# A change to a kernel

A Trainium2 kernel in Tile for eight cores. Each change is traced through the code before it is run; then its result is given, and at the end why.

## The inputs

From the reference program:

~~~python
kernel_name = 'mk_adaln_d1_jaxref_r8_443441'
~~~

The reference program's inputs, by name, type and shape, before any split over the cores:

~~~text
L0_attn_hidden_states: bfloat16 [8, 512, 128]
L0_attn_Wq: bfloat16 [128, 1024]
L0_attn_Wk: bfloat16 [128, 1024]
L0_attn_Wv: bfloat16 [128, 1024]
L0_attn_Wo: bfloat16 [1024, 128]
L0_attn_rel_bias: bfloat16 [32, 16]
L0_ffn_Wg: bfloat16 [8, 128]
L0_ffn_W1: bfloat16 [8, 352, 128]
L0_ffn_W2: bfloat16 [8, 352, 128]
L0_ffn_W3: bfloat16 [8, 128, 352]
L0_c: bfloat16 [8, 128]
L0_wmod: bfloat16 [128, 768]
~~~

## The kernel

This version passes the check below.

~~~python
import ml_dtypes
import numpy as np
from concourse import mybir
import concourse.bass as bass
F = mybir.dt.float32
FR = mybir.dt.float32r
BF = mybir.dt.bfloat16
U32 = mybir.dt.uint32
A = mybir.AluOpType
AF = mybir.ActivationFunctionType
AX = mybir.AxisListType
S, D, H, DK, E, HID = 512, 128, 16, 64, 8, 352
NB, MAXD = 32, 128
SHIFT = 20.0
NEARW = 474
H0 = (0, 128, 224)
GL = 601
RL = 1023
def input_shard_spec():
    ax = ("core_a", "core_b", "hbm")
    return {"L0_attn_hidden_states": (ax, None, None), "L0_c": (ax, None)}
def _bucket(rp):
    rp = np.asarray(rp)
    nb = NB // 2
    ret = (rp > 0).astype(np.int32) * nb
    a = np.abs(rp)
    me = nb // 2
    f = np.maximum(a, 1).astype(np.float32)
    large = me + (np.log(f / np.float32(me)) / np.float32(np.log(MAXD / me)) * np.float32(nb - me)).astype(np.int32)
    large = np.minimum(large, nb - 1)
    return ret + np.where(a < me, a, large)
def _consts():
    n = np.arange(GL)
    oh = np.zeros((NB, GL), np.float32)
    oh[_bucket(383 - n), n] += 1.0
    oh[15] -= 1.0
    dl = np.zeros((NB, 128), np.float32)
    dl[31] += 1.0
    dl[15] -= 1.0
    rel = np.concatenate([oh, dl], 1)
    sel = np.zeros((E, E, 128), np.float32)
    for e in range(E):
        sel[e, e] = 1.0
    return rel, sel.reshape(E, E * 128), np.eye(128, dtype=np.float32)
EBW = {
    0: {0: (0, 218), 1: (0, 256), 2: (0, 256), 3: None},
    1: {0: None, 1: (0, 90), 2: (0, 218), 3: (0, 256)},
}
def kernel(tc, ins, outs):
    nc = tc.nc
    rel_np, sel_np, eye_np = _consts()
    rel_d = nc.inline_tensor(rel_np.astype(ml_dtypes.bfloat16), name="c_rel")
    eye_d = nc.inline_tensor(eye_np, name="c_eye")
    rel2 = np.zeros((NB, RL), np.float32)
    rel2[_bucket(S - 1 - np.arange(RL)), np.arange(RL)] = 1.0
    rel2_d = nc.inline_tensor(rel2, name="c_rel2")
    bex = nc.dram_tensor("bias_rows", [8, 2, 128, RL - 127], F)
    rscr = nc.dram_tensor("r_scratch", [H, RL], F)
    gscr = nc.dram_tensor("g_scratch", [H, GL], F)
    x_in, c_in = ins["L0_attn_hidden_states"], ins["L0_c"]
    PE, ACT, DVE, POOL = (
        mybir.EngineType.PE,
        mybir.EngineType.Activation,
        mybir.EngineType.DVE,
        mybir.EngineType.Pool,
    )
    with tc.sbuf_pool(name="sb", bufs=1) as sb, tc.sbuf_pool(name="wk", bufs=1) as wk, tc.sbuf_pool(
        name="nz", bufs=2
    ) as nz, tc.sbuf_pool(name="fw", bufs=3) as fw, tc.psum_pool(
        name="ps", bufs=1
    ) as ps, tc.sbuf_pool(name="ebp", bufs=3) as ebp, tc.sbuf_pool(name="pp", bufs=5) as pp:
        SP = mybir.EngineType.SP
        EVERY = {PE, ACT, DVE, POOL, SP}
        pro = tc.manual_schedule(engines=EVERY)
        pro.__enter__()
        c_b = sb.tile([128, 1], BF, name="c_b")
        nc.scalar.dma_start(c_b[:], c_in[0:1, :].rearrange("o d -> d o"))
        x_b = sb.tile([128, 4, 128], BF, name="x_b")
        nc.sync.dma_start(x_b[:].rearrange("p (h c) d -> p h c d", h=2), x_in[0].rearrange("(h p c) d -> p h c d", h=2, c=2))
        wmod_b = sb.tile([128, 768], BF, name="wmod_b")
        nc.scalar.dma_start(wmod_b[:], ins["L0_wmod"][:, :])
        nc.scalar.preload_act_table_set("natural_log_exp_and_others")
        eye = sb.tile([128, 128], F, name="eye")
        nc.sync.dma_start(eye[:], eye_d[:, :])
        relc = sb.tile([NB, GL + 128], BF, name="relc")
        nc.gpsimd.dma_start(relc[:], rel_d[:, :])
        rb_b = sb.tile([NB, H], BF, name="rb_b")
        nc.gpsimd.dma_start(rb_b[:], ins["L0_attn_rel_bias"][:, :])
        wq = sb.tile([128, 1024], BF, name="wq")
        nc.sync.dma_start(wq[:], ins["L0_attn_Wq"][:, :])
        wkk = sb.tile([128, 1024], BF, name="wkk")
        nc.sync.dma_start(wkk[:], ins["L0_attn_Wk"][:, :])
        wv = sb.tile([128, 1024], FR, name="wv")
        warm = sb.tile([128, S], BF, name="warm")
        nc.vector.memset(warm[:], 0.0)
        shiftc = sb.tile([128, 1], F, name="shiftc")
        nc.vector.memset(shiftc[:], -SHIFT)
        epsc = sb.tile([128, 1], F, name="epsc")
        nc.vector.memset(epsc[:], 1e-5)
        nhalf = sb.tile([128, 2], F, name="nhalf")
        nc.vector.memset(nhalf[:], -0.5)
        addc = sb.tile([128, 4], F, name="addc")
        nc.vector.memset(addc[:, 0:4:2], 0.0)
        nc.vector.memset(addc[:, 1:4:2], 1.0)
        vt = sb.tile([128, 4, 8, 3, 64], FR, name="vt")
        nc.gpsimd.memset(vt[:, :, :, 1, :].bitcast(F), 1.0)
        iot = sb.tile([128, 2, E], F, name="iot")
        modv = sb.tile([128, 4], F, name="modv")
        gB = sb.tile([128, 128], F, name="gB")
        gB0 = sb.tile([128, 128], F, name="gB0")
        clow = sb.tile([128, H], F, name="clow")
        ot = sb.tile([128, 8, S], FR, name="ot")
        x2 = sb.tile([128, 4, 128], F, name="x2")
        def gtile(shape, name, dt=F):
            return ps.tile(shape, dt, name=name, tag="g", bufs=3)
        def htile(h, shape, name):
            return ps.tile(shape, F, name=name, tag="m") if h else gtile(shape, name)
        wps = ps.tile([128, S], F, name="wps", tag="m")
        def warmup(n):
            for _ in range(n):
                nc.tensor.matmul(wps[:], warm[:, 0:128], warm[:], start=True, stop=True)
        def filler(n, t=None):
            t = t or ps.tile([128, S], F, name="fil", tag="m")
            for _ in range(n):
                nc.tensor.matmul(t[:], warm[:, 0:128], warm[:], start=True, stop=True)
        ec = wk.tile([128, 2], F, name="ec")
        nc.scalar.activation(ec[:, 0:1], c_b[:], AF.Exp, scale=-1.0)
        nc.vector.tensor_scalar(ec[:, 1:2], ec[:, 0:1], 1.0, None, op0=A.add)
        nc.vector.reciprocal(ec[:, 1:2], ec[:, 1:2])
        sc = wk.tile([128, 1], F, name="sc")
        nc.gpsimd.tensor_tensor(sc[:], c_b[:], ec[:, 1:2], op=A.mult)
        scp = wk.tile([128, 2], BF, name="scp")
        nc.gpsimd.tensor_copy(scp[:, 0:1], sc[:])
        nc.gpsimd.tensor_tensor(scp[:, 1:2], sc[:], scp[:, 0:1], op=A.subtract)
        nc.gpsimd.dma_start(wv[:, 0:512], ins["L0_attn_Wv"][:, 0:512])
        st = wk.tile([128, 4, 6], F, name="st")
        mv = wk.tile([128, 4, 2], F, name="mv")
        rs = wk.tile([128, 4], F, name="rs")
        rstd = wk.tile([128, 4], F, name="rstd")
        for h in range(2):
            cs = slice(2 * h, 2 * h + 2)
            for c in (2 * h, 2 * h + 1):
                nc.vector.bn_stats(st[:, c, :], x_b[:, c, :])
            for c in (2 * h, 2 * h + 1):
                nc.vector.bn_aggr(mv[:, c, :], st[:, c, :])
            nc.scalar.activation(rs[:, cs], mv[:, cs, 1], AF.Ln, bias=epsc[:, 0:1])
            nc.scalar.activation(rstd[:, cs], rs[:, cs], AF.Exp, scale=-0.5)
        xh = wk.tile([128, 4, 128], F, name="xh", tag="xh")
        mp = gtile([128, 512], "mp")
        def mod_vectors():
            warmup(9)
            for n, i in enumerate((0, 1, 3, 4)):
                for k in range(2):
                    nc.tensor.matmul(
                        mp[:, n : n + 1], wmod_b[:, i * 128 : (i + 1) * 128], scp[:, k : k + 1], start=(k == 0), stop=(k == 1)
                    )
            warmup(2)
            nc.vector.tensor_tensor(modv[:], mp[:, 0:4], addc[:], op=A.add)
        for c in range(4):
            if c == 2:
                mod_vectors()
            nc.vector.tensor_scalar(
                xh[:, c, :], x_b[:, c, :], mv[:, c, 0:1], rstd[:, c : c + 1], op0=A.subtract, op1=A.mult
            )
        rb = wk.tile([NB, H], F, name="rb")
        gsb = wk.tile([H, GL], F, name="gsb")
        halves = ((0, 301), (301, GL))
        h32 = wk.tile([128, S], F, name="h32", tag="h32")
        hh = sb.tile([128, S], BF, name="hh")
        hl = sb.tile([128, S], BF, name="hl")
        hhr = sb.tile([128, S], BF, name="hhr")
        hlr = sb.tile([128, S], BF, name="hlr")
        hr = sb.tile([128, S], FR, name="hr")
        gps = [gtile([H, 301], "gps"), None]
        for h in range(2):
            hT = gtile([128, 256], "hT")
            for c in range(2):
                nc.tensor.transpose(hT[:, c * 128 : c * 128 + 128], xh[:, 2 * h + c, :], eye[:])
            lo, hi = halves[h]
            if h:
                gps[1] = gtile([H, 301], "gps")
            nc.tensor.matmul(gps[h][:, 0 : hi - lo], rb_b[:], relc[:, lo:hi], start=True, stop=True)
            cols = slice(h * 256, h * 256 + 256)
            nc.scalar.activation(
                h32[:, cols].rearrange("d (p c) -> d c p", c=2),
                hT[:].rearrange("d (c p) -> d c p", c=2),
                AF.Identity,
                bias=modv[:, 0:1],
                scale=modv[:, 1:2],
            )
            nc.vector.tensor_copy(hh[:, cols], h32[:, cols])
            nc.vector.tensor_tensor(hl[:, cols], h32[:, cols], hh[:, cols], op=A.subtract)
        warmup(3)
        for h, (lo, hi) in enumerate(halves):
            nc.scalar.activation(gsb[:, lo:hi], gps[h][:, 0 : hi - lo], AF.Exp)
        nc.sync.dma_start(gscr[:, :], gsb[:])
        nc.gpsimd.tensor_copy(hhr[:], hh[:, ::-1])
        nc.vector.tensor_copy(hlr[:], hl[:, ::-1])
        nc.gpsimd.tensor_copy(hr[:], h32[:, ::-1])
        nc.gpsimd.dma_start(wv[:, 512:1024], ins["L0_attn_Wv"][:, 512:1024])
        nc.vector.tensor_copy(rb[:], rb_b[:])
        for e in range(E):
            nc.gpsimd.memset(iot[:, :, e], float(e))
        vtc = sb.tile([128, 2, 8, 2, 64], FR, name="vtc")
        def low_table():
            mp2 = htile(1, [128, H], "mp2")
            nc.tensor.matmul(mp2[:], relc[:, GL : GL + 128], rb_b[:], start=True, stop=True)
            nc.scalar.activation(clow[:], mp2[:], AF.Exp)
            for a in range(2):
                nc.gpsimd.tensor_copy(
                    vtc[:, a, :, 1 - a, :],
                    clow[:].rearrange("p (i a) -> p a i", a=2)[:, a, :].unsqueeze(2).to_broadcast([128, 8, 64]),
                )
        gaT = sb.tile([128, 1], F, name="gaT")
        scB = wk.tile([128, 2, 128], BF, name="scB", tag="scB")
        def gate_rows():
            for k in range(2):
                nc.gpsimd.tensor_copy(scB[:, k, :], scp[:, k : k + 1].to_broadcast([128, 128]))
        def gate_vectors():
            mp3 = gtile([128, 129], "mp3")
            for k in range(2):
                nc.tensor.matmul(
                    mp3[:, 0:128], scB[:, k, :], wmod_b[:, 5 * 128 : 6 * 128], start=(k == 0), stop=(k == 1), skip_group_check=True
                )
            for k in range(2):
                nc.tensor.matmul(
                    mp3[:, 128:129], wmod_b[:, 2 * 128 : 3 * 128], scp[:, k : k + 1], start=False, stop=(k == 1), skip_group_check=True
                )
            sg2 = wk.tile([128, 129], F, name="sg2")
            nc.vector.tensor_scalar(sg2[:], mp3[:], 0.0, 2.0, op0=A.is_ge, op1=A.mult)
            gn_ = wk.tile([128, 129], F, name="gn_")
            nc.vector.tensor_scalar(gn_[:], mp3[:], -1.0, 0.25, op0=A.mult, op1=A.max)
            nc.vector.tensor_tensor(gn_[:], gn_[:], mp3[:], op=A.max)
            nc.vector.scalar_tensor_tensor(gB[:], sg2[:, 0:128], -1.0, gn_[:, 0:128], op0=A.add, op1=A.mult)
            nc.vector.scalar_tensor_tensor(gaT[:], sg2[:, 128:129], -1.0, gn_[:, 128:129], op0=A.add, op1=A.mult)
        def load_eb(i):
            t = ebp.tile([128, 2, NEARW], F, name="eb")
            g0 = gscr[2 * i : 2 * i + 2, :]
            nc.sync.dma_start(t[:], bass.AP(tensor=g0.tensor, offset=g0.offset, ap=[[1, 128], [GL, 2], [1, NEARW]]))
            return t
        wg_b = sb.tile([E, 128], BF, name="wg_b")
        w3t = sb.tile([128, 3, E, 128], BF, name="w3t")
        w1t = sb.tile([128, E * HID], BF, name="w1t")
        w2t = sb.tile([128, E * HID], BF, name="w2t")
        wo_r = sb.tile([128, 8, 128], FR, name="wo_r")
        wgf = wk.tile([E, 128], F, name="wgf")
        sel8 = wk.tile([8, 4, 2, 64], FR, name="sel8", tag="h32")
        zr = wk.tile([8, 2, 64], F, name="zr")
        def late_loads(n):
            if n == 2:
                nc.sync.dma_start(wg_b[:], ins["L0_ffn_Wg"][:, :])
            if n == 4:
                for u, h0 in enumerate(H0):
                    nc.sync.dma_start_transpose(
                        w3t[:, u, :, :].rearrange("p e d -> p (e d)"),
                        ins["L0_ffn_W3"].rearrange("e d h -> (e d) h")[:, h0 : h0 + 128],
                    )
            if n == 1:
                nc.sync.dma_start_transpose(w1t[:, 0 : E * HID], ins["L0_ffn_W1"].rearrange("e h d -> (e h) d"))
            if n == 3:
                nc.sync.dma_start_transpose(w2t[:, 0 : E * HID], ins["L0_ffn_W2"].rearrange("e h d -> (e h) d"))
        def late_prep(n):
            if n == 2:
                gate_rows()
            if n == 3:
                nc.gpsimd.dma_start(wo_r[:], ins["L0_attn_Wo"].rearrange("(c p) d -> p c d", p=128))
                nc.gpsimd.tensor_copy(wgf[:], wg_b[:])
                nc.gpsimd.memset(onec[:], 1.0)
            if n == 8:
                nc.gpsimd.tensor_copy(gB0[:], gB[:])
                nc.gpsimd.memset(gB0[0 : H0[1] + 128 - H0[2], :], 0.0)
            if n == 12:
                for a in range(2):
                    nc.gpsimd.tensor_copy(
                        sel8[:, :, a, :], eye[0:8, a * 4 : a * 4 + 4].unsqueeze(2).to_broadcast([8, 4, 64])
                    )
        qk_hi = sb.tile([128, 8, 2, S], BF, name="qk_hi")
        qk_lo = sb.tile([128, 8, 2, S], BF, name="qk_lo")
        NQ = S // 2
        def proj_qk(i):
            for m, (w, hs_) in enumerate(((wq, (hh, hl)), (wkk, (hhr, hlr)))):
                pj = gtile([128, S], "prj") if i else psa.tile([128, S], F, name="prj0", tag="sp", bufs=2)
                for n in range(2):
                    nc.tensor.matmul(pj[:], w[:, i * 128 : (i + 1) * 128], hs_[n][:], start=(n == 0), stop=(n == 1))
                nc.scalar.copy(qk_hi[:, i, m, :], pj[:])
                nc.vector.tensor_tensor(qk_lo[:, i, m, :], pj[:], qk_hi[:, i, m, :], op=A.subtract)
        def proj_v(j, half):
            pj = htile(j == 3 and half == 0, [128, S], "prv")
            rev = slice((3 - j) * 128, (4 - j) * 128)
            nc.tensor.matmul(pj[:], hr[:, rev], wv[:, half * 512 : (half + 1) * 512], start=True, stop=True)
            srcv = pj[:].rearrange("p (h u d) -> p h u d", u=2, d=64)
            dst = vt[:, j, half * 4 : half * 4 + 4, 0:3:2, :]
            if j % 2:
                nc.vector.tensor_copy(dst, srcv)
            else:
                nc.scalar.copy(dst, srcv)
            if j == 3:
                hs_ = slice(half * 4, half * 4 + 4)
                for a in range(2):
                    nc.gpsimd.tensor_tensor(
                        vtc[:, a, hs_, a, :],
                        vt[:, 3, hs_, 2 * a, :].bitcast(F),
                        clow[:].rearrange("p (i a) -> p a i", a=2)[:, a, hs_].unsqueeze(2).to_broadcast([128, 4, 64]),
                        op=A.mult,
                    )
        Ps, pvt, ozt = {}, {}, {}
        later = []
        JU = {0: ((0, 1), (2, 3)), 1: ((1, 2), (3, 0))}
        def scores(s, u):
            h, i = s
            q0 = h * NQ
            sp = psa.tile([128, 2, 2, NQ], F, name="sp", tag="sp", bufs=2)
            P = pp.tile([128, 2, 2, NQ], FR, name="P")
            for g, j in enumerate(JU[h][u]):
                for n, (kk, qq) in enumerate(((qk_hi, qk_hi), (qk_lo, qk_hi), (qk_hi, qk_lo))):
                    for a in range(2):
                        r = slice(a * 64, a * 64 + 64)
                        nc.tensor.matmul(
                            sp[:, a, g, :],
                            kk[r, i, 1, (3 - j) * 128 : (4 - j) * 128],
                            qq[r, i, 0, q0 : q0 + NQ],
                            start=(n == 0 and g == 0),
                            stop=(n == 2),
                            skip_group_check=True,
                        )
            nc.scalar.activation(P[:], sp[:], AF.Exp, bias=shiftc[:, 0:1], scale=0.25)
            for g, j in enumerate(JU[h][u]):
                if EBW[h][j]:
                    w = EBW[h][j][1]
                    m0 = q0 - 128 * j + 256
                    args = (P[:, :, g, 0:w], P[:, :, g, 0:w].bitcast(F), ebs[s][:, :, m0 : m0 + w])
                    if (h, j) in ((0, 1), (1, 3)) or (s, j) == ((1, 7), 2):
                        later.append((u, args))
                    else:
                        nc.gpsimd.tensor_tensor(*args, op=A.mult)
            Ps[s, u] = P
        def late_mults(us=(0, 1)):
            for u, args in later:
                if u in us:
                    nc.vector.tensor_tensor(*args, op=A.mult)
            later[:] = [x for x in later if x[0] not in us]
        def pv(s):
            h, i = s
            t = gtile([128, 2, NQ], "pv") if slot_no(s) % 2 and slot_no(s) >= 5 else ps.tile([128, 2, NQ], F, name="pv", tag="m")
            for u in range(2):
                P = Ps.pop((s, u))
                for g, j in enumerate(JU[h][u]):
                    for a in range(2):
                        nc.tensor.matmul(
                            t[:, a, :],
                            (vtc[:, a, i, :, :] if (h, j) == (0, 3) else vt[:, j, i, a : a + 2, :]).rearrange("p u d -> p (u d)"),
                            P[:, a, g, :],
                            start=(u == 0 and g == 0 and a == 0),
                            stop=(u == 1 and g == 1),
                            skip_group_check=True,
                        )
            pvt[s] = t
        def slot_no(s):
            return s[0] * 8 + s[1]
        def evac(s):
            t = pvt.pop(s)
            k = slot_no(s)
            if k % 2 == 0:
                ozt[k // 2] = nz.tile([128, 2, 2, NQ], F, name="oz", bufs=2)
            oz = ozt[k // 2]
            if k == 15:
                nc.scalar.copy(oz[:, k % 2], t[:])
            else:
                nc.vector.tensor_copy(oz[:, k % 2], t[:])
            for dst in ("zr", "zc") if k >= 14 else ("zc",):
                for a in range(2):
                    z = 64 - a * 64
                    row = oz[z : z + 1, k % 2, a, :].rearrange("o (x y) -> o x y", x=4)
                    if dst == "zr":
                        nc.sync.dma_start(zr[a * 4 : a * 4 + 4, k - 14, :], row)
                    else:
                        nc.sync.dma_start(zc[k * 8 + a * 4 : k * 8 + a * 4 + 4, :], row)
        zris = []
        def recip(k):
            if not zris:
                zris.append(wk.tile([8, 2, 64], FR, name="zri", tag="scB"))
            zri = zris[0]
            with nc.allow_low_precision(reason="fp32r matmul operand"):
                nc.vector.reciprocal(zri[:, k - 14, :], zr[:, k - 14, :])
        def spread(k):
            rz = ps.tile([128, 4, NQ // 4], F, name="rz", tag="m")
            for x in range(4):
                nc.tensor.matmul(
                    rz[:, x, :],
                    sel8[:, x, :, :].rearrange("p a d -> p (a d)"),
                    zris[0][:, k - 14, :],
                    start=(x == 0),
                    stop=True,
                    skip_group_check=True,
                )
            inv = rz[:].rearrange("p x y -> p (x y)")
            if k == 15:
                norm_scale(k, inv)
            else:
                rs14 = nz.tile([128, 2, NQ], F, name="lnz", bufs=2)
                nc.scalar.copy(rs14[:, 0, :], inv)
                norm_scale(k, rs14[:, 0, :], nc.gpsimd)
        def norm_scale(k, rz, eng=None):
            h, i = SL[k]
            oz = ozt[k // 2]
            for a in range(2):
                r = slice(a * 64, a * 64 + 64)
                (eng or nc.vector).tensor_tensor(
                    ot[r, i, h * NQ : (h + 1) * NQ].rearrange("k (c p) -> k p c", c=2),
                    oz[r, k % 2, a, :].rearrange("k (p c) -> k p c", c=2),
                    rz[r, :].rearrange("k (p c) -> k p c", c=2),
                    op=A.mult,
                )
        lnzs = {}
        def norm_ln(k):
            oz = ozt[k // 2]
            lnz = nz.tile([128, 2, NQ], F, name="lnz", bufs=2)
            for a in range(2):
                o, z = a * 64, 64 - a * 64
                nc.scalar.activation(lnz[o : o + 64, :, :], oz[z : z + 64, :, a, :], AF.Ln)
            lnzs[k] = lnz
        def norm_exp(k):
            nc.scalar.activation(lnzs[k][:], lnzs[k][:], AF.Exp, scale=-1.0)
        def norm_pair_scale(k):
            for j in range(2):
                norm_scale(k + j, lnzs[k][:, j, :])
        zc = sb.tile([128, NQ // 4], F, name="zc")
        okz = sb.tile([128, 1], F, name="okz")
        okb = sb.tile([H, 1], F, name="okb")
        onec = sb.tile([128, 1], F, name="onec")
        flag = sb.tile([1, 1], mybir.dt.int32, name="flag")
        def in_range(ok, src, lo, hi, shape, name, tag):
            g1 = wk.tile(shape, F, name=name, tag=tag)
            nc.vector.tensor_scalar(g1[:], src[:], lo, None, op0=A.is_ge)
            nc.vector.scalar_tensor_tensor(g1[:], src[:], hi, g1[:], op0=A.is_le, op1=A.mult)
            nc.vector.tensor_reduce(ok[:], g1[:], axis=AX.X, op=A.min)
        def bias_check():
            in_range(okb, gsb, float(np.exp(-30.0)), float(np.exp(30.0)), [H, GL], "gbs", "xh")
        def z_check():
            in_range(okz, zc, 2.0**-60, 2.0**60, [128, NQ // 4], "gzs", "gzs")
        def z_count():
            t = htile(1, [1, 1], "cnt")
            nc.tensor.matmul(t[:], okz[:], onec[:], start=True, stop=False)
            nc.tensor.matmul(t[:], okb[:], onec[0:H, :], start=False, stop=True)
            nc.vector.tensor_scalar(flag[:], t[:], 128.0 + H - 0.5, None, op0=A.is_lt)
        aos = {}
        def wo_part(h, lo, hi):
            if lo == 0:
                aos[h] = gtile([128, NQ], "ao")
            ao = aos[h]
            for i in range(lo, hi):
                nc.tensor.matmul(ao[:], wo_r[:, i, :], ot[:, i, h * NQ : (h + 1) * NQ], start=(i == 0), stop=(i == 7))
        def wo_done(h):
            ao = aos[h]
            aoT = nz.tile([128, NQ], F, name="tmp", tag="tmp")
            if h:
                nc.scalar.activation(aoT[:], ao[:], AF.Identity, scale=gaT[:, 0:1])
            else:
                nc.vector.tensor_scalar(aoT[:], ao[:], gaT[:, 0:1], None, op0=A.mult)
            aos[h] = aoT
        def wo_mm(h):
            wo_part(h, 0, 8)
            wo_done(h)
        h2f = sb.tile([128, S], F, name="h2f")
        h2b = sb.tile([128, S], BF, name="h2b")
        wgT = wk.tile([128, E], F, name="wgT")
        def wg_prep():
            t = gtile([128, E], "wgp")
            nc.tensor.transpose(t[:], wgf[:], eye[0:E, 0:E])
            nc.vector.tensor_copy(wgT[:], t[:])
        xh2s, lns = {}, {}
        wts = sb.tile([128, 4, E], F, name="wts")
        def ln2_a(h):
            aoT = aos.pop(h)
            cs = slice(2 * h, 2 * h + 2)
            at = htile(h, [128, 2, 128], "at")
            for c in range(2):
                nc.tensor.transpose(at[:, c, :], aoT[:, c * 128 : (c + 1) * 128], eye[:])
            nc.vector.tensor_tensor(x2[:, cs, :], at[:], x_b[:, cs, :], op=A.add)
            st = nz.tile([128, 2, 6], F, name="st2")
            for c in range(2):
                nc.vector.bn_stats(st[:, c, :], x2[:, 2 * h + c, :])
            lns[h] = st
        def ln2_s(h):
            st = lns[h]
            mv = nz.tile([128, 2, 2], F, name="mv2")
            for c in range(2):
                nc.vector.bn_aggr(mv[:, c, :], st[:, c, :])
            rs = nz.tile([128, 2], F, name="rs2")
            nc.vector.tensor_scalar(rs[:], mv[:, :, 1], 1e-5, None, op0=A.add)
            rstd = nz.tile([128, 2], F, name="rstd2")
            lns[h] = (mv, rs, rstd)
        def ln2_r(h, act=False):
            mv, rs, rstd = lns[h]
            if act:
                nc.scalar.activation(rs[:], rs[:], AF.Ln)
                nc.scalar.activation(rstd[:], rs[:], AF.Exp, scale=-0.5)
            else:
                nc.gpsimd.tensor_tensor(rstd[:], rs[:], nhalf[:], op=A.pow)
        def ln2_x(h):
            mv, rs, rstd = lns.pop(h)
            xh2 = nz.tile([128, 2, 128], F, name="xh2", bufs=1)
            for c in range(2):
                nc.vector.tensor_scalar(
                    xh2[:, c, :], x2[:, 2 * h + c, :], mv[:, c, 0:1], rstd[:, c : c + 1], op0=A.subtract, op1=A.mult
                )
            xh2s[h] = xh2
        def ln2_b(h):
            xh2 = xh2s.pop(h)
            t = htile(h, [128, NQ], "hT2")
            for c in range(2):
                nc.tensor.transpose(t[:, c * 128 : (c + 1) * 128], xh2[:, c, :], eye[:])
            hs_ = slice(h * NQ, (h + 1) * NQ)
            if h:
                for dst in (h2b, h2f):
                    nc.scalar.activation(dst[:, hs_], t[:], AF.Identity, bias=modv[:, 2:3], scale=modv[:, 3:4])
            else:
                nc.vector.tensor_scalar(h2f[:, hs_], t[:], modv[:, 3:4], modv[:, 2:3], op0=A.mult, op1=A.add)
                nc.vector.tensor_copy(h2b[:, hs_], h2f[:, hs_])
        rts, rbs = {}, {}
        def router_a(h):
            t = gtile([128, 2, E], "scp2")
            for c in range(2):
                nc.tensor.matmul(
                    t[:, c, :], h2f[:, h * NQ + c * 128 : h * NQ + (c + 1) * 128], wgT[:], start=True, stop=True
                )
            rts[h] = t
        def router_b(h):
            t = rts.pop(h)
            scs = nz.tile([128, 2, E], F, name="scs")
            nc.vector.tensor_copy(scs[:], t[:])
            m8 = nz.tile([128, 2, 8], F, name="m8")
            i8 = nz.tile([128, 2, 8], U32, name="i8")
            for c in range(2):
                nc.vector.max(m8[:, c, :], scs[:, c, :])
            for c in range(2):
                nc.vector.max_index(i8[:, c, :], m8[:, c, :], scs[:, c, :])
            rbs[h] = (scs, i8)
        def router_c(h):
            scs, i8 = rbs.pop(h)
            idf = nz.tile([128, 2, 2], F, name="idf")
            nc.gpsimd.tensor_copy(idf[:], i8[:, :, 0:2])
            mk0 = nz.tile([128, 2, E], F, name="mk0")
            mk1 = nz.tile([128, 2, E], F, name="mk1")
            nc.vector.tensor_tensor(mk0[:], iot[:], idf[:, :, 0:1].to_broadcast([128, 2, E]), op=A.is_equal)
            nc.vector.tensor_tensor(mk1[:], iot[:], idf[:, :, 1:2].to_broadcast([128, 2, E]), op=A.is_equal)
            mk = nz.tile([128, 2, E], F, name="mk")
            nc.gpsimd.tensor_tensor(mk[:], mk0[:], mk1[:], op=A.add)
            nc.gpsimd.tensor_tensor(wts[:, 2 * h : 2 * h + 2, :], mk[:], scs[:], op=A.mult)
        chunks = [(e, u, h0) for e in range(E) for u, h0 in enumerate(H0)]
        sgs, acts, ys = {}, {}, {}
        def gate(h, k):
            fine = (h, k) == (1, 11)
            gt = pf.tile([128, 2, NQ], F, name="gt", tag="gt", bufs=2)
            for n in range(2):
                e, u, h0 = chunks[2 * k + n]
                col = e * HID + h0
                nc.tensor.matmul(
                    gt[:, n, :], w1t[:, col : col + 128], h2b[:, h * NQ : (h + 1) * NQ], start=True, stop=True, skip_group_check=True
                )
            sg = fw.tile([128, 2, NQ], BF, name="sg")
            for n in range(2) if fine else ():
                nc.scalar.activation(sg[:, n, :], gt[:, n, :], AF.Silu)
            if not fine:
                nc.scalar.activation(sg[:], gt[:], AF.Silu)
            sgs[h, k] = sg
        def upm(h, k):
            ut = pf.tile([128, 2, NQ], F, name="ut", tag="ut", bufs=2)
            for n in range(2):
                e, u, h0 = chunks[2 * k + n]
                col = e * HID + h0
                nc.tensor.matmul(
                    ut[:, n, :], w2t[:, col : col + 128], h2b[:, h * NQ : (h + 1) * NQ], start=True, stop=True, skip_group_check=True
                )
            act = fw.tile([128, 2, NQ], BF, name="act")
            sg = sgs.pop((h, k))
            if (h, k) == (1, 11):
                for n in range(2):
                    nc.vector.tensor_tensor(act[:, n, :], ut[:, n, :], sg[:, n, :], op=A.mult)
            else:
                nc.vector.tensor_tensor(act[:], ut[:], sg[:], op=A.mult)
            acts[h, k] = act
        def ymm(h, k):
            act = acts.pop((h, k))
            for n in range(2):
                e, u, h0 = chunks[2 * k + n]
                if u == 0:
                    ys[h] = gtile([128, 2, 128], "y")
                y = ys[h]
                for c in range(2):
                    nc.tensor.matmul(
                        y[:, c, :],
                        act[:, n, c * 128 : (c + 1) * 128],
                        w3t[:, u, e, :],
                        start=(u == 0 and c == 0),
                        stop=(u == 2),
                        skip_group_check=True,
                    )
                if u == 2:
                    combine(h, e, y)
        def combine(h, e, y):
            wt = wts[:, 2 * h : 2 * h + 2, :]
            xs = x2[:, 2 * h : 2 * h + 2, :]
            if e >= E - 2 or (h == 1 and e == 3):
                for c in range(2):
                    nc.vector.scalar_tensor_tensor(
                        mine[:, h, c, :] if e == E - 1 else xs[:, c, :],
                        y[:, c, :],
                        wt[:, c, e : e + 1],
                        xs[:, c, :],
                        op0=A.mult,
                        op1=A.add,
                    )
            else:
                yw = fw.tile([128, 2, 128], F, name="yw")
                for c in range(2):
                    nc.scalar.activation(yw[:, c, :], y[:, c, :], AF.Identity, scale=wt[:, c, e : e + 1])
                nc.gpsimd.tensor_tensor(xs, xs, yw[:], op=A.add)
        def w3_group(u):
            w = w3t[:, u, :, :]
            g = gB0 if u == 2 else gB
            nc.vector.tensor_tensor(w, w, g[:].unsqueeze(1).to_broadcast([128, E, 128]), op=A.mult)
        def slow_attention():
            rt = pp.tile([128, 2, 2, NQ], FR, name="P")
            oh2 = rt[0:NB, :, :, :].rearrange("p a b c -> p (a b c)").bitcast(F)[:, 0:RL]
            nc.sync.dma_start(oh2, rel2_d[:, :])
            gt2 = pp.tile([128, 2, 2, NQ], FR, name="P")
            tb = gt2[0:H, :, :, :].rearrange("p a b c -> p (a b c)").bitcast(F)[:, 0:RL]
            for lo, hi in ((0, 512), (512, RL)):
                t = gtile([H, 512], "rtab")
                nc.tensor.matmul(t[:, 0 : hi - lo], rb[:], oh2[:, lo:hi], start=True, stop=True)
                nc.vector.tensor_copy(tb[:, lo:hi], t[:, 0 : hi - lo])
            nc.sync.dma_start(rscr[:, :], tb)
            r0 = rscr[0:1, :]
            nc.sync.dma_start(
                bex.rearrange("i a p n -> p (i a) n"),
                bass.AP(tensor=r0.tensor, offset=r0.offset, ap=[[1, 128], [RL, H], [1, RL - 127]]),
            )
            with tc.For_i(0, 8, 1) as i:
                vs_t = pp.tile([128, 4, 1, 3, 64], FR, name="P")
                nc.vector.tensor_copy(vs_t[:], vt[:, :, bass.ds(i, 1), :, :].bitcast(F))
                qs_t = pp.tile([128, 2, 1, 2, S], BF, name="P")
                nc.vector.tensor_copy(qs_t[:, 0], qk_hi[:, bass.ds(i, 1), :, :])
                nc.vector.tensor_copy(qs_t[:, 1], qk_lo[:, bass.ds(i, 1), :, :])
                for a in range(2):
                    for c in range(4):
                        slow_block(i, a, c, vs_t, qs_t)
        def slow_block(i, a, c, vs_t, qs_t):
            r = slice(a * 64, a * 64 + 64)
            bt = pp.tile([128, 2, 2, NQ], FR, name="P")
            bias = bt[:, 0, :, :].rearrange("p a b -> p (a b)").bitcast(F)
            sc_t = bt[:, 1, :, :].rearrange("p a b -> p (a b)").bitcast(F)
            pt_t = pp.tile([128, 2, 2, NQ], FR, name="P")
            pT = pt_t[:, 0, :, :].rearrange("p a b -> p (a b)")
            d = bass.ds(i, 1)
            nc.sync.dma_start(bias, bex[d, a, :, 128 * c : 128 * c + S].rearrange("o p n -> (o p) n"))
            t = gtile([128, S], "ssc")
            for n, (kk, qq) in enumerate(((0, 0), (1, 0), (0, 1))):
                nc.tensor.matmul(
                    t[:],
                    qs_t[r, qq, 0, 0, c * 128 : (c + 1) * 128],
                    qs_t[r, kk, 0, 1, :],
                    start=(n == 0),
                    stop=(n == 2),
                )
            nc.vector.scalar_tensor_tensor(sc_t, t[:], 0.25, bias, op0=A.mult, op1=A.add)
            mx = nz.tile([128, 4], F, name="smx")
            nc.vector.tensor_reduce(mx[:, 0:1], sc_t, axis=AX.X, op=A.max)
            nc.vector.tensor_scalar(mx[:, 1:2], mx[:, 0:1], -1.0, None, op0=A.mult)
            nc.scalar.activation(bias, sc_t, AF.Exp, bias=mx[:, 1:2])
            nc.vector.tensor_reduce(mx[:, 2:3], bias, axis=AX.X, op=A.add)
            nc.vector.reciprocal(mx[:, 3:4], mx[:, 2:3])
            nc.vector.tensor_scalar(bias, bias, mx[:, 3:4], None, op0=A.mult)
            tt = gtile([128, 4, 128], "spt")
            for n in range(4):
                nc.tensor.transpose(tt[:, n, :], bias[:, n * 128 : (n + 1) * 128], eye[:])
            nc.vector.tensor_copy(pT, tt[:].rearrange("p a b -> p (a b)"))
            o = gtile([128, 128], "spo")
            for n in range(4):
                nc.tensor.matmul(
                    o[:],
                    vs_t[:, 3 - n, 0, a : a + 2, :].rearrange("p u d -> p (u d)"),
                    pT[:, n * 128 : (n + 1) * 128],
                    start=(n == 0),
                    stop=(n == 3),
                )
            h, lo = c // 2, (c % 2) * 64
            nc.vector.tensor_copy(
                ot[r, d, h * NQ : (h + 1) * NQ].rearrange("k o (c p) -> k (o p) c", c=2)[:, lo : lo + 64, :],
                o[r, :].rearrange("k (p c) -> k p c", c=2),
            )
        mine = sb.tile([128, 2, 2, 128], BF, name="mine")
        def ffn_step(h, k):
            if k + 2 < 12:
                gate(h, k + 2)
                upm(h, k + 2)
            elif (h, k) == (0, 10):
                gate(1, 0)
                upm(1, 0)
            ymm(h, k)
        def slow_ffn():
            with tc.For_i(0, E, 1) as e:
                y = gtile([128, 2, 128], "sy")
                for u, h0 in enumerate(H0):
                    t = pf.tile([128, 2, NQ], F, name="sgt", tag="gt", bufs=2)
                    for n, w in enumerate((w1t, w2t)):
                        nc.tensor.matmul(
                            t[:, n, :],
                            w[:, bass.ds(e * HID + h0, 128)],
                            h2b[:, 0:NQ],
                            start=True,
                            stop=True,
                            skip_group_check=True,
                        )
                    sg = pp.tile([128, 2, NQ], BF, name="P")
                    nc.scalar.activation(sg[:, 0, :], t[:, 0, :], AF.Silu)
                    act = pp.tile([128, 2, NQ], BF, name="P")
                    nc.vector.tensor_tensor(act[:, 0, :], t[:, 1, :], sg[:, 0, :], op=A.mult)
                    for c in range(2):
                        nc.tensor.matmul(
                            y[:, c, :],
                            act[:, 0, c * 128 : (c + 1) * 128],
                            w3t[:, u, bass.ds(e, 1), :].rearrange("p o n -> p (o n)"),
                            start=(u == 0 and c == 0),
                            stop=(u == 2),
                            skip_group_check=True,
                        )
                for c in range(2):
                    nc.vector.scalar_tensor_tensor(
                        x2[:, c, :], y[:, c, :], wts[:, c, bass.ds(e, 1)], x2[:, c, :], op0=A.mult, op1=A.add
                    )
            nc.vector.tensor_copy(mine[:, 0, :, :], x2[:, 0:2, :])
            for k in range(1):
                sg = pp.tile([128, 2, NQ], BF, name="P")
                for n, w in enumerate((w1t, w2t)):
                    t = pf.tile([128, 2, NQ], F, name="sgt", tag="gt", bufs=2)
                    for j in range(2):
                        e, u, h0 = chunks[2 * k + j]
                        nc.tensor.matmul(
                            t[:, j, :], w[:, e * HID + h0 : e * HID + h0 + 128], h2b[:, NQ:], start=True, stop=True, skip_group_check=True
                        )
                    if n == 0:
                        nc.scalar.activation(sg[:], t[:], AF.Silu)
                    else:
                        nc.vector.tensor_tensor(acts[1, k][:], t[:], sg[:], op=A.mult)
        every = [sb.tile([128, 8, 256], BF, name=f"every{h}") for h in range(2)]
        def exchange(h, parts):
            w = 128 // parts
            rows = [slice(i * w, (i + 1) * w) for i in range(parts)]
            with tc.collective(
                replica_groups=[list(range(8))], shared_outs=[every[h][r] for r in rows], sems=parts
            ) as cc:
                for r, recv in zip(rows, cc.sems):
                    cc.remote_dma_broadcast_einops(
                        every[h][r],
                        mine[r, h, :, :].rearrange("p c d -> p (c d)"),
                        remote_sem=recv,
                        repeat="R p f -> S p R f",
                    )
                for n, (r, recv) in enumerate(zip(rows, cc.sems)):
                    cc.wait_inc(recv, 16, acquire=[every[h][r]])
                    (nc.scalar if n % 2 else nc.sync).dma_start(
                        outs[0][:, h * NQ + 2 * r.start : h * NQ + 2 * r.stop, :].rearrange(
                            "r (p c) d -> p r (c d)", c=2
                        ),
                        every[h][r],
                    )
        pro.__exit__(None, None, None)
        SL = [(h, i) for h in range(2) for i in range(8)]
        psa_cm = tc.psum_pool(name="psa", bufs=1)
        psa = psa_cm.__enter__()
        ebs = {}
        dums = wk.tile([128, 1], F, name="dums")
        with tc.manual_schedule(engines={PE, ACT, POOL, SP}):
            ebs[0, 0] = load_eb(0)
            ebs[0, 1] = load_eb(1)
            proj_qk(0)
            low_table()
            for j in range(4):
                proj_v(j, 0)
            proj_qk(1)
            dve = tc.manual_schedule(engines={DVE})
            dve.__enter__()
            for n in range(16):
                s = SL[n]
                if n + 2 < 16:
                    ebs[SL[n + 2]] = load_eb(SL[n + 2][1])
                late_loads(n)
                if n == 15:
                    norm_ln(12)
                    norm_exp(12)
                scores(s, 0)
                scores(s, 1)
                if n == 15:
                    nc.scalar.activation(dums[:], shiftc[:], AF.Silu)
                if n < 6:
                    proj_qk(n + 2)
                if 1 <= n < 5:
                    proj_v(n - 1, 1)
                if n >= 1:
                    pv(SL[n - 1])
                    if n == 15:
                        router_a(0)
                        filler(6, gtile([128, S], "fil"))
                    if n == 5:
                        late_mults()
                    evac(SL[n - 1])
                    if n == 15:
                        late_mults((0,))
                        late_mults()
                        router_b(0)
                        router_c(0)
                late_prep(n)
                late_mults()
                if n == 14:
                    ln2_b(0)
                if 3 <= n < 14 and n % 2:
                    norm_ln(n - 3)
                if 4 <= n < 15 and n % 2 == 0:
                    norm_exp(n - 4)
                    norm_pair_scale(n - 4)
                if n == 2:
                    bias_check()
                if n == 5:
                    gate_vectors()
                if n in (7, 10, 11):
                    w3_group((7, 10, 11).index(n))
                if n == 9:
                    wg_prep()
                if n == 11:
                    wo_mm(0)
                if n == 12:
                    ln2_a(0)
                    ln2_s(0)
                if n == 13:
                    ln2_r(0, True)
                    ln2_x(0)
            psa_cm.__exit__(None, None, None)
            pf_cm = tc.psum_pool(name="pf", bufs=1)
            pf = pf_cm.__enter__()
            for m in range(2):
                gate(0, m)
            for m in range(2):
                upm(0, m)
            pv(SL[15])
            recip(14)
            evac(SL[15])
            for j in range(2):
                norm_scale(12 + j, lnzs[12][:, j, :], nc.gpsimd)
            for k in range(12):
                if k == 2:
                    recip(15)
                ffn_step(0, k)
                if k == 0:
                    wo_part(1, 0, 4)
                if k == 1:
                    spread(14)
                if k == 2:
                    wo_part(1, 4, 6)
                    spread(15)
                if k == 4:
                    wo_part(1, 6, 8)
                    wo_done(1)
                if k == 5:
                    ln2_a(1)
                    ln2_s(1)
                    ln2_r(1)
                if k == 6:
                    filler(1)
                    ln2_x(1)
                if k == 8:
                    ln2_b(1)
                    z_check()
                if k == 10:
                    z_count()
            filler(4, gtile([128, S], "fil"))
            unsafe = nc.values_load(flag[0:1, 0:1], min_val=0, max_val=1)
            dve.__exit__(None, None, None)
            with tc.If(unsafe > 0):
                slow_attention()
                for h in range(2):
                    wo_mm(h)
                    ln2_a(h)
                    ln2_s(h)
                    ln2_r(h)
                    ln2_x(h)
                    ln2_b(h)
                router_a(0)
                router_b(0)
                router_c(0)
                nc.scalar.preload_act_table_set("silu_and_others")
                slow_ffn()
            exchange(0, 1)
            with tc.manual_schedule(engines={DVE}):
                gate(1, 1)
                router_a(1)
                router_b(1)
                upm(1, 1)
                router_c(1)
                for k in range(12):
                    ffn_step(1, k)
            exchange(1, 4)
        pf_cm.__exit__(None, None, None)
~~~

## The check

Each version is built for the chip and then run in the instruction-level simulator with its race detector on. The run must end, and the outputs must be finite and agree with the reference within bounds. A version can fail by a data race, a semaphore race, a deadlock, NaN or inf, wrong values, a read of memory that it has not written, or a refusal by the build. The simulator fills memory that was never written with NaN and refuses most reads of bytes that still belong to an earlier tile. Tile gives a tile its slot at its first write; tiles of one tag take their slots in the order in which the code first writes them, while other ready work may be reordered; a deadlock over slots is found when the kernel is built. The race detector takes semaphore waits and drains, with what follows from them, as order. Queue order serves between TensorE's matmuls and transposes, except in the row-tile case below; on another engine it does not order a compute instruction's write after an earlier compute instruction's read, whatever the distance. It also counts as data races, when nothing orders them, two engines on one PSUM bank and 32-partition quadrant, reads included; two matmuls from different row tiles of one tiling mode into one bank and quadrant; and two Pool instructions in which different Q7 cores both read or both write the same 16 partitions, the cores being counted from each operand's start partition. A wait on an engine's compute instruction covers its earlier compute instructions. Most reads of SBUF or PSUM bytes last written under another tensor's name are refused, padding included.

## Change 1, to the kernel above

~~~diff
--- before.py
+++ after.py
@@ -512,11 +512,10 @@
                 nc.tensor.transpose(t[:, c * 128 : (c + 1) * 128], xh2[:, c, :], eye[:])
             hs_ = slice(h * NQ, (h + 1) * NQ)
             if h:
-                for dst in (h2b, h2f):
-                    nc.scalar.activation(dst[:, hs_], t[:], AF.Identity, bias=modv[:, 2:3], scale=modv[:, 3:4])
+                nc.scalar.activation(h2f[:, hs_], t[:], AF.Identity, bias=modv[:, 2:3], scale=modv[:, 3:4])
             else:
                 nc.vector.tensor_scalar(h2f[:, hs_], t[:], modv[:, 3:4], modv[:, 2:3], op0=A.mult, op1=A.add)
-                nc.vector.tensor_copy(h2b[:, hs_], h2f[:, hs_])
+            (nc.gpsimd if h else nc.vector).tensor_copy(h2b[:, hs_], h2f[:, hs_])
         rts, rbs = {}, {}
         def router_a(h):
             t = gtile([128, 2, E], "scp2")
@@ -871,7 +870,7 @@
                 if k == 8:
                     ln2_b(1)
                     z_check()
-                if k == 10:
+                if k == 9:
                     z_count()
             filler(4, gtile([128, S], "fil"))
             unsafe = nc.values_load(flag[0:1, 0:1], min_val=0, max_val=1)
~~~

### Trace

1. The diff, in order.
 - `ln2_b`, `if h` branch: the two ACT Identity writes (h2b, then h2f) become one, to `h2f[:, hs_]`, still read from the "hT2" PSUM tile (tag "m").
 - `ln2_b`, tail: one `tensor_copy(h2b[:, hs_], h2f[:, hs_])`, on Pool for h=1 and on DVE for h=0.
 - Main loop: `z_count()` moves from k == 10 to k == 9. It touches the "cnt" tile (tag "m", bufs=1), okz, okb, onec and flag.

2. For h=0, `hs_` is 0:256. DVE writes h2f by `tensor_scalar` and then copies it to h2b. The statement has only left the else block; engine, operands and order are unchanged.

3. For h=1, `hs_` is 256:512. Is the Pool operand pair legal? Both h2f (F) and h2b (BF) are `sb` tiles of [128, 512]. The Trainium skill's PSUM page bars GpSimd from PSUM, but the PSUM source `t` is read only by ACT. The copy spans 128 partitions from 0 with dense 256-element rows, and casts fp32 to bf16 as `tensor_copy(scp[:, 0:1], sc[:])` does on Pool. The operands are accepted.

4. Are the copied bytes written first, and with the right values? ACT writes h2f[:, 256:512] as scale*t+bias in fp32 immediately before the copy in code, so Tile records a read after write from ACT to Pool and emits a semaphore. Previously the same affine result was rounded to bf16 by ACT; now it is stored in fp32 and rounded by Pool. h2b differs at most in rounding, and h2f is identical for `router_a(1)`.

5. Readers of h2b[:, 256:512]: the first is `gate(1, 0)` in `ffn_step(0, 10)`, then `upm(1, 0)`. `ln2_b(1)` is called at k == 8, so two steps separate them, and the PE wait now names Pool rather than ACT. Later steps 0..9 at h=1 issue gates 2..11, and `gate(1, 1)` follows the If. `slow_ffn` reads `h2b[:, NQ:]` after `ln2_b(1)` in the If. All are recorded tile accesses after the write.

6. Can the rewrite in the If race? `slow_attention` is followed by `ln2_b(1)`, where ACT rewrites h2f after the k == 8 Pool read, and Pool rewrites h2b after PE read it for `gate(1, 0)` and `upm(1, 0)`. These are write-after-read pairs across engines, which Tile tracks by access history. Pool against Pool on h2b starts at partition 0 both times, so each Q7 core keeps its own 16 partitions. No pair of different cores arises.

7. Pool neighbours at k == 8: `ymm(0, 8)` holds chunks 16 and 17, (e=5, u=1) and (e=5, u=2), so `combine(0, 5)` puts the x2 add on Pool ahead of the copy. That add waits for ACT's yw, which waits for PE's y. The copy waits for ACT's h2f, which waits for PE transposes of xh2, written at k == 6 by DVE. None waits for k == 10 work. Could the in-order Pool queue close a circle with `gate(1, 0)`? Its predecessors all sit earlier in PE, ACT and DVE order, so the graph runs forward.

8. `z_count` at k == 9: okz comes from `z_check()` at k == 8 on DVE, whose zc rows came by sync DMAs in `evac`, the last in `evac(SL[15])` before the loop. okb came from `bias_check` at n == 2; onec was set at n == 3. Every operand is written before the matmuls.

9. Slots of tag "m" near the move: rz at k=1 and k=2, "at" at k=5, "fil" at k=6, hT2 at k=8, cnt at k=9. With one slot, does cnt wait for something behind it? It needs ACT's single read of hT2, queued at k == 8, and DVE's z_check, also queued at k == 8. DVE's flag write then waits for cnt, before the multiply of `upm(1, 0)` at k=10. PE does not need that multiply before cnt. The order of first writes is the same as before, and no cycle forms.

10. `flag` is still written before `values_load`, now one step sooner. Its count is unchanged: 128 + 16 against the threshold 143.5. In the cnt bank the two matmuls still form one group, start then stop, and the DVE read waits on PE.

11. Weighing: the riskiest access is Pool's write of h2b[:, 256:512], read by PE in `gate(1, 0)` at k=10. It is closed by the tracked dependency from `nc.gpsimd ... tensor_copy(h2b[:, hs_], h2f[:, hs_])` and by its placement at k == 8. No step reached a failure, so the forecast is a pass.

Verdict before the run: it passes the check (chance of passing: 94 in 100).

### Result

The version passed the check.

## Why change 1 passed

A near version deadlocked:

~~~text
concourse.bass_interp.DeadlockException: Deadlock detected!
Tile cnt_1569 (needed by I-1570, InstMatmult from kernel.py::443) is waiting for a slot of tag 'm' of pool 'ps' (bufs=1); all of that tag's slots are held by hT2_1546.
If the tiles on a line above must be live at the same time, raise bufs= for their tag or give some of them another tag.
Core 0, ins I-1571, InstMatmult from kernel.py::444 deadlocked waiting for instruction I-1570, InstMatmult from kernel.py::443 to start in instruction I-1571
Core 0, ins I-1572, InstTensorScalarPtr from kernel.py::445 deadlocked waiting for instruction I-1571, InstMatmult from kernel.py::444 to complete in instruction I-1572
[cut]
~~~

From that version to this one:

~~~diff
--- before.py
+++ after.py
@@ -506,8 +506,5 @@
                 )
             xh2s[h] = xh2
-        hT2s = []
-        def ln2_f():
-            nc.scalar.activation(h2f[:, NQ:], hT2s.pop()[:], AF.Identity, bias=modv[:, 2:3], scale=modv[:, 3:4])
-        def ln2_b(h, early=True):
+        def ln2_b(h):
             xh2 = xh2s.pop(h)
             t = htile(h, [128, NQ], "hT2")
@@ -516,12 +513,8 @@
             hs_ = slice(h * NQ, (h + 1) * NQ)
             if h:
-                nc.scalar.activation(h2b[:, hs_], t[:], AF.Identity, bias=modv[:, 2:3], scale=modv[:, 3:4])
-                if early:
-                    nc.scalar.activation(h2f[:, hs_], t[:], AF.Identity, bias=modv[:, 2:3], scale=modv[:, 3:4])
-                else:
-                    hT2s.append(t)
+                nc.scalar.activation(h2f[:, hs_], t[:], AF.Identity, bias=modv[:, 2:3], scale=modv[:, 3:4])
             else:
                 nc.vector.tensor_scalar(h2f[:, hs_], t[:], modv[:, 3:4], modv[:, 2:3], op0=A.mult, op1=A.add)
-                nc.vector.tensor_copy(h2b[:, hs_], h2f[:, hs_])
+            (nc.gpsimd if h else nc.vector).tensor_copy(h2b[:, hs_], h2f[:, hs_])
         rts, rbs = {}, {}
         def router_a(h):
@@ -876,10 +869,8 @@
                     ln2_x(1)
                 if k == 8:
-                    ln2_b(1, False)
+                    ln2_b(1)
                     z_check()
                 if k == 9:
                     z_count()
-                if k == 11:
-                    ln2_f()
             filler(4, gtile([128, S], "fil"))
             unsafe = nc.values_load(flag[0:1, 0:1], min_val=0, max_val=1)
~~~

The riskiest place is the one slot of tag "m" (bufs=1), which hT2 and then cnt must share. `htile(h, [128, NQ], "hT2")` with h=1 takes it at k == 8, and `htile(1, [1, 1], "cnt")` needs it at k == 9. The slot comes free only after the last reader of hT2.

Here that reader is the single `nc.scalar.activation(h2f[:, hs_], t[:], AF.Identity, ...)`, issued inside `ln2_b(1)`, ahead of `z_count()`. The Pool copy takes its source from h2f in SBUF, so it does not hold the PSUM tile.

The near version also ran `z_count()` at k == 9, but `ln2_b(1, False)` put the tile in `hT2s`, and `ln2_f()` read it only at k == 11. The message says that cnt waits for tag 'm' and that hT2_1546 holds all its slots. That reader stood behind the waiting matmul in code order. The code closes the circle through the fixed orders of PE and ACT: the matmuls of `gate(1, 0)` at k == 10 stand behind cnt on PE, and their Silu stands ahead of the late read on ACT; the cut message does not print that part.

The new h2b values are also safe: ACT writes h2f before Pool reads it, and `gate(1, 0)` reads h2b at k == 10, after Pool's write.

On a chip. No chip run of this version is shown, and a pass in the simulator leaves that open.

The trace in hindsight. The forecast was right. Step 9 decided it: cnt needs "ACT's single read of hT2, queued at k == 8", which is the line that the near version had moved behind cnt. Steps 4 and 5 close the value and the order of the new Pool copy.

Step 8 is right that the last zc rows came "in `evac(SL[15])` before the loop": the loop in question is `for k in range(12)`. Recounted: chunks 16 and 17 are (5, 1) and (5, 2), and 128 + 16 - 0.5 is 143.5. 

The pass settles the doubt in step 7 about the Pool queue for the simulator only.

To carry over. When a use of a one-slot PSUM tag is moved earlier in a manual schedule, check that every reader of the tile that holds the slot is issued before the new tile's first write. A copy taken from the SBUF result instead of the PSUM tile shortens that hold.
